# Layer-normed rotary attention, then an expert-choice gated feed-forward layer

A Trainium2 kernel in raw Bass, and a series of changes to it. Each change is traced through the code, then its result is given.

The kernel runs in two parts, each with one instruction stream per engine ordered by explicit semaphores. In `attention_part` the loop over blocks scores keys, exponentiates and sums values for block `b`, while 26 numbered side jobs prepare block `nxt` through the two PSUM banks `side[job % 2]`, and block `prev` is divided and projected. pe opens a job after a `side_free` count and dve drains it after a `side_full` count, both derived from the job's number. In `expert_part` each unit gathers 512 rows; pe computes gate and up products into `g_ps` and `u_ps` and the four down tiles into `rows_ps(t)`. act and dve split operands into high and low parts, dve scales the tiles into `y`, and pool scatters them into `out` with an add.

## The inputs

The reference program's inputs, by name, type and shape:

~~~text
L0_attn_x: float32 [8, 1024, 256]
L0_attn_ln_w: float32 [256]
L0_attn_ln_b: float32 [256]
L0_attn_Wq: float32 [256, 256]
L0_attn_bq: float32 [256]
L0_attn_Wk: float32 [256, 256]
L0_attn_bk: float32 [256]
L0_attn_Wv: float32 [256, 256]
L0_attn_bv: float32 [256]
L0_attn_Wo: float32 [256, 256]
L0_attn_bo: float32 [256]
L0_ffn_gate_w: float32 [256, 8]
L0_ffn_Wg: float32 [8, 256, 512]
L0_ffn_Wu: float32 [8, 256, 512]
L0_ffn_Wd: float32 [8, 512, 256]
~~~

## The kernel

This version passes the check below. Parts that the changes do not touch are left out, as marked.

~~~python
from contextlib import ExitStack
import concourse.bass as bass
import numpy as np
from concourse import mybir
ACT = mybir.ActivationFunctionType
ALU = mybir.AluOpType
AX_X = mybir.AxisListType.X
F32 = mybir.dt.float32
F32R = mybir.dt.float32r
BF16 = mybir.dt.bfloat16
U32 = mybir.dt.uint32
P = 128
LN_EPS = 1e-5
NHEAD = 16
NEXPERT = 8
DMA = 16
HPG = 4
KEYS_W = 32
NPART = 3
RUNS = (3, 2, 1)
SCORE_LIMIT = 78.0
VALUE_LIMIT = 32.0
class Tally:
    def __init__(self, sem, per):
        self.sem, self.per, self.base, self.count = sem, per, 0, 0
    def start(self, n):
        self.base, self.count = n * self.per, 0
    def mark(self, instruction):
        instruction.then_inc(self.sem, 1)
        self.count += 1
        assert self.count <= self.per
    def settle(self, eng, wait=None):
        if wait:
            wait(eng, self.sem, self.base + self.count)
        else:
            eng.wait_ge(self.sem, self.base + self.count)
    def end(self):
        assert self.count == self.per, (self.count, self.per)
def build(nc, x, ln_w, ln_b, wq_t, wk_t, wv_t, wo_t, bq, bk, bv, bo, gate_w, wg, wu, wd,
          cos, sin, ident, row0, heads, out):
    T, D = x.shape
    NB = 8
    S = T // NB
    TT = S // P
    DC = D // P
    HALF = S // 2
    HT = HALF // P
    HD = D // NHEAD
    HR = HD // 2
    NG = NHEAD // HPG
    KT = S // P
    STEPS = NG * 2 * KT
    ROWS = sum(RUNS) * HD
    SHIFT = ROWS
    FULL = ROWS + NPART
    SCALE = float(HD) ** -0.5
    E = NEXPERT
    CAP = 2 * S // E
    BE = NB * E
    F = wg.shape[2]
    FC = F // P
    q_dram = nc.dram_tensor("q_parts", (NB, NPART, 2, HR, NHEAD, S), BF16).ap()
    k_dram = nc.dram_tensor("k_parts", (NB, NPART, 2, HR, NHEAD, S), BF16).ap()
    shift_dram = nc.dram_tensor("shift_parts", (NB, NG, NPART, HPG * KT, P), BF16).ap()
    o_dram = nc.dram_tensor("o_sums", (NB, 2, NG, HPG, 2, HD, HALF), F32).ap()
    rec_dram = nc.dram_tensor("den_recs", (NB, 2, NHEAD, HALF), F32).ap()
    xn_dram = nc.dram_tensor("xn_rows", (T, D), F32).ap()
    outer = ExitStack()
    with outer:
        def sem(name):
            return outer.enter_context(nc.semaphore(name))
        def keep(name, shape, dt):
            return outer.enter_context(nc.sbuf_tensor(name, shape, dt))
# ... lines 74 to 82 left out
def attention_part(nc, ctx, g):
# ... lines 84 to 89 left out
    def sb(name, shape, dt=F32):
        return ctx.enter_context(nc.sbuf_tensor(name, shape, dt))
    def ps(name, shape):
        return ctx.enter_context(nc.psum_tensor(name, shape, F32))
    def sem(name):
        return ctx.enter_context(nc.semaphore(name))
    w_hi = [sb(f"w_hi{i}", [P, DC, D], F32R) for i in range(4)]
    w_lo = [sb(f"w_lo{i}", [P, DC, D], F32R) for i in range(4)]
    WQ, WK, WV, WO = range(4)
# ... lines 99 to 141 left out
    side = [ps(f"side{i}", [P, HALF]) for i in range(2)]
    const_in, weights_in = sem("const_in"), sem("weights_in")
    ones_set, zeros_set, heads_set, passed = sem("ones_set"), sem("zeros_set"), sem("heads_set"), sem("passed")
    const_set, weights_split, weights_high = sem("const_set"), sem("weights_split"), sem("weights_high")
# ... lines 146 to 159 left out
    o_out = [sem(f"o_out{i}") for i in range(2)]
    den_in, den_done, rec_out = sem("den_in"), sem("den_done"), sem("rec_out")
    sums_in, base_in, y_out = sem("sums_in"), sem("base_in"), sem("y_out")
    at_split, wo_done, y_ready = sem("at_split"), sem("wo_done"), sem("y_ready")
    aff_turned, top_copied = sem("aff_turned"), sem("top_copied")
    dve_n = Tally(sem("dve_n"), 2)
    dve_a = Tally(sem("dve_a"), 14)
    dve_b = Tally(sem("dve_b"), 4)
    dve_f = Tally(sem("dve_f"), 3)
    rotated, divided, sq_ready, v_peaked, bound_ready = (sem(n) for n in ("rotated", "divided", "sq_ready", "v_peaked", "bound_ready"))
    dve_d = Tally(sem("dve_d"), 4)
    dve_t = Tally(sem("dve_t"), 3 * CAP // 8)
    pool_a = Tally(sem("pool_a"), 4)
    HPC = P // HD
    CONSTS = 12
    JOB = ((0, 1, 2, 3, 4, 5, 6, 7, 8, 11), (9, 10, 12, 13, 14, 15, 16, 17, 18, 22))
    VJOB = (19, 20, 21, 23)
    V_AFTER = {(1, 8): (0, 1, 2), (1, 9): (3,)}
    PJOB = 24
    JOBS = PJOB + 2
    HJOBS = len(JOB[0])
    LIMIT = (SCORE_LIMIT / SCALE) ** 2
    LIMIT_BITS = int(np.float32(LIMIT).view(np.int32))
    QUARTERS = S // (2 * P)
    PARTS_DMA = 2 * DMA
    STACK_DMA = 2 * len(RUNS) * DMA
    HALF_STEPS = (((5, 6), (7, 8), (9, 10), (11, 12), (13, 14),
                   (15, 16, 17), (18, 19, 20), (21, 22, 23), (24, 25, 26), (31, 32)),
                  ((27, 28), (29, 30), (33, 34), (35, 36), (37, 38),
                   (39, 40, 41), (42, 43, 44), (45, 46, 47), (48, 49, 50), (56, 57)))
    V_STEPS = ((51, 51, 52), (52, 53, 53), (54, 54, 55), (57, 58, 58))
    PEAK_STEP = (60, 61)
    EXTRA_STEP = 54
    assert EXTRA_STEP % 3 == 0 and (STEPS - 1) % 3 == 0
    WO_STEPS = ((11, 12, 13), (14, 15, 16), (37, 38, 39), (40, 41, 42))
    NORM_STEP, ROUTER_STEP, AFFINITY_STEP = (2, 15), (15, 39), (18, 42)
    ROTARY_STEP, PARTS_STEP = ((21, 26), (45, 50)), ((25, 29), (46, 51))
    DEN_STEP, SPLIT_STEP = (3, 24), (9, 34)
    TOP_OPS = 3 * CAP // 8
    raw_weights = [probs[0][:, i, :].rearrange("p (c n) -> p c n", c=DC) for i in range(4)]
    def in_order():
        return sorted(((th, k) for th in range(2) for k in range(HJOBS)), key=lambda tk: JOB[tk[0]][tk[1]])
    def probs_of(s):
        return s % 3 if s < EXTRA_STEP else 1 if s == EXTRA_STEP else (s - EXTRA_STEP - 1) % 3
    def steps_since(s):
        return next(n for n in range(1, STEPS) if probs_of((s - n) % STEPS) == probs_of(s))
    def need(eng, s, value):
        if not isinstance(value, int) or value > 0:
            eng.wait_ge(s, value)
    def hold(eng, s, value):
        need(eng, s, value)
        if not isinstance(value, int):
            eng.sem_inc(passed, 1)
    def scores_wide(eng, b):
        hold(eng, bound_ready, b + 1)
        bits = bound[0:1, b:b + 1] if isinstance(b, int) else bound[0:1, bass.ds(b, 1)]
        return eng.value_load(bits.bitcast(mybir.dt.int32), min_val=0, max_val=2 ** 31 - 1) > LIMIT_BITS
    def passes_on(eng, *counts):
        for s, n in counts:
            eng.sem_inc(s, n)
    block = ctx.enter_context(nc.Block())
    @block.sync
    def _(sp):
        consts = ((ident_sb[:, :], g["ident"]), (row0_sb[:, :], g["row0"]),
# ... lines 224 to 231 left out
                  (bo_sb[:, :], g["bo"].partition_broadcast(P)))
        assert len(consts) == CONSTS
        for i, name in enumerate(("wq_t", "wk_t", "wv_t", "wo_t")):
            sp.dma_start(raw_weights[i], g[name].rearrange("(c p) n -> p c n", p=P)).then_inc(weights_in, DMA)
        for to, of in consts:
            sp.dma_start(to, of).then_inc(const_in, DMA)
        def load_stack(b, hg):
            par, heads, r = hg % 2, slice(hg * HPG, (hg + 1) * HPG), 0
# ... lines 240 to 248 left out
        def store_parts(n, th):
            hold(sp, parts_ready, 2 * n + th + 1)
            for src, dram in ((0, q_dram), (1, k_dram)):
                sp.dma_start(dram[n, :, :, :, :, th * HALF:(th + 1) * HALF].rearrange("p a i h n -> (i h) (p a) n"),
                             parts[src][:, :, :, :].rearrange("k p a n -> k (p a) n")).then_inc(parts_out, DMA)
# ... lines 254 to 264 left out
        def store_o(b, il):
            i = b * 2 * NG + il
            hold(sp, o_copied, i + 1)
            sp.dma_start(o_dram[b, il % 2, il // 2].rearrange("j w r n -> (j w r) n"),
                         o_sb[il % 2][:, :]).then_inc(o_out[il % 2], DMA)
# ... lines 270 to 279 left out
        def load_base(d):
            hold(sp, base_out, 2 * DMA * (d + 1))
            rows = out[bass.ds(d * S, S), :].rearrange("(t p) n -> p t n", p=P)
            sp.dma_start(base[:, :, :], rows).then_inc(base_in, DMA)
        def spread_rec(d, qh):
            hold(sp, den_done, 2 * d + qh + 1)
            sp.dma_start(rec_dram[d, qh].rearrange("h (c n) -> (h c) n", c=P // NHEAD), den_rec[:, :])\
              .then_inc(rec_out, DMA)
            hold(sp, rec_out, DMA * (2 * d + qh + 1))
            for c in range(DC):
                src = rec_dram[d, qh, c * HPC:(c + 1) * HPC].unsqueeze(1).to_broadcast([HPC, HD, HALF])
                sp.dma_start(rec[:, c, :], src).then_inc(sums_in, DMA)
        def store_y(d):
            rows = out[bass.ds(d * S, S), :].rearrange("(t p) n -> p t n", p=P)
            for hf in range(2):
                hold(sp, y_ready, QUARTERS * d + 2 * hf + 2)
                sp.dma_start(rows[:, hf * HT:(hf + 1) * HT, :], base[:, hf * HT:(hf + 1) * HT, :])\
                  .then_inc(y_out, DMA)
        def first_stack(n):
            hold(sp, parts_out, (n + 1) * 2 * PARTS_DMA)
            load_stack(n, 0)
        def attend(b, nxt, prev):
# ... lines 302 to 304 left out
            shift_rows(b, 0, wide)
            if prev is not None:
                store_o(prev, 2 * NG - 1)
                load_sums(prev, 0)
# ... lines 309 to 314 left out
            store_o(b, 1)
            if prev is not None:
                load_sums(prev, 1)
                spread_rec(prev, 1)
            store_o(b, 2)
            if nxt is not None:
                store_parts(nxt, 0)
            hold(sp, exp_done[1], b * STEPS + 4 * KT)
# ... lines 323 to 325 left out
            store_o(b, 4)
            if prev is not None:
                store_y(prev)
                hold(sp, y_out, 2 * DMA * (prev + 1))
            hold(sp, exp_done[1], b * STEPS + 6 * KT)
            shift_rows(b, 3, wide)
            store_o(b, 5)
            if nxt is not None:
                store_parts(nxt, 1)
                first_stack(nxt)
# ... lines 336 to 352 left out
    def _(pool):
# ... lines 354 to 357 left out
        def load_x(n, th):
            hold(pool, base_out, DMA * (2 * n + th))
            pool.dma_start(xin[:, :, :], x[bass.ds(n * S + th * HALF, HALF), :]
                           .rearrange("(t p) n -> p t n", p=P)).then_inc(x_in, DMA)
        def deviations(n, th):
            u = 2 * n + th
            pool_a.start(u)
            for stats_done, mv, ve, rstd, rstd_done in ((stats1_done, mv1, ve1, rstd1, rstd1_done),
                                                        (stats2_done, mv2, ve2, rstd2, rstd2_done)):
                hold(pool, stats_done, u + 1)
                pool_a.mark(pool.tensor_scalar(ve[:, :], mv[:, :, 1], LN_EPS, None, ALU.add))
                pool_a.settle(pool, hold)
                pool.tensor_tensor(rstd[:, :], ve[:, :], minus_half[:, :], ALU.pow).then_inc(rstd_done, 1)
        def base_rows(n, th):
            out_rows = xn_dram[bass.ds(n * S + th * HALF, HALF), :].rearrange("(t p) n -> p t n", p=P)
            pool.dma_start(out_rows, xn[:, :, :]).then_inc(xn_out, DMA)
            pool_a.mark(pool.tensor_tensor(xin[:, :, :], xin[:, :, :], xn[:, :, :], ALU.add))
            pool_a.settle(pool, hold)
            for t in range(HT):
                last = pool.tensor_tensor(xin[:, t, :], xin[:, t, :], bo_sb[:, :], ALU.add)
            pool_a.mark(last)
            pool_a.settle(pool, hold)
            to = out[bass.ds(n * S + th * HALF, HALF), :].rearrange("(t p) n -> p t n", p=P)
            pool.dma_start(to, xin[:, :, :]).then_inc(base_out, DMA)
            pool_a.end()
        def set_v(b, hg):
            hold(pool, pv_done, (b * NG + hg - 1) * 2 * KT)
            pool.tensor_copy(v_ones[hg % 2][:, :, :, 0:HD],
                             v_sb[:, :, hg * HPG * HD:(hg + 1) * HPG * HD]
                             .rearrange("p t (j d) -> p t j d", j=HPG)).then_inc(v_ones_ready, 1)
        def squares(n, th):
            hold(pool, rotated, 2 * n + th + 1)
            for i in range(4):
                last = pool.tensor_tensor(square[i][:, :], qk[i][:, :], qk[i][:, :], ALU.mult)
            last.then_inc(sq_ready, 1)
        def divide(d, qh):
            hold(pool, sums_in, (2 * d + qh + 1) * 2 * DC * DMA)
            pool.tensor_tensor(num[:, :, :], num[:, :, :], rec[:, :, :], ALU.mult).then_inc(divided, 1)
        def attend(b, nxt, prev):
            if nxt is not None:
                load_x(nxt, 0)
            set_v(b, 1)
            if nxt is not None:
                deviations(nxt, 0)
            if prev is not None:
                divide(prev, 0)
            if nxt is not None:
                base_rows(nxt, 0)
                load_x(nxt, 1)
            set_v(b, 2)
            if nxt is not None:
                deviations(nxt, 1)
                squares(nxt, 0)
                base_rows(nxt, 1)
            if prev is not None:
                divide(prev, 1)
            set_v(b, 3)
            if nxt is not None:
                squares(nxt, 1)
                hold(pool, side_free, nxt * JOBS + PJOB)
                set_v(nxt, 0)
        hold(pool, const_in, CONSTS * DMA)
        hold(pool, const_set, 3)
        deviations(0, 0)
        base_rows(0, 0)
        load_x(0, 1)
        deviations(0, 1)
        base_rows(0, 1)
        squares(0, 0)
        squares(0, 1)
        hold(pool, side_free, PJOB)
        set_v(0, 0)
        attend(0, 1, None)
        with pool.Fori(1, NB - 1) as b:
            attend(b, b + 1, b - 1)
        attend(NB - 1, None, NB - 2)
        divide(NB - 1, 0)
        divide(NB - 1, 1)
        hold(pool, base_out, 2 * DMA * NB)
        hold(pool, xn_out, 2 * DMA * NB)
    @block.scalar
    def _(act):
        def router(n, th):
            act.wait_ge(side_free, n * JOBS + JOB[th][4] + 1)
            act.activation(lg_exp[:, :, :], lg[:, :, :], ACT.Exp).then_inc(lg_exped, 1)
        def attend(b, nxt, prev):
            for s in range(STEPS):
                at = b * STEPS + s
                for i in range(2):
                    act.wait_ge(qk_done[i], at + 1)
                    if i == 0:
                        need(act, pv_done, at - steps_since(s) + 1)
                    act.activation(probs[probs_of(s)][:, 2 * i:2 * i + 2, :], score[i][:, :, :], ACT.Exp,
                                   scale=SCALE).then_inc(exp_done[i], 1)
                if nxt is not None and s in ROUTER_STEP:
                    router(nxt, ROUTER_STEP.index(s))
        act.wait_ge(weights_in, 4 * DMA)
        for i in range(4):
            act.copy(w_hi[i][:, :, :], raw_weights[i]).then_inc(weights_high, 1)
        router(0, 0)
        router(0, 1)
        act.wait_ge(weights_split, 1)
        attend(0, 1, None)
        with act.Fori(1, NB - 1) as b:
            attend(b, b + 1, b - 1)
        attend(NB - 1, None, NB - 2)
    @block.tensor
    def _(pe):
        def open_side(n, job):
            need(pe, side_free, n * JOBS + job - 1)
            return side[job % 2]
        def half_job(n, th, k, piece):
            u, job = 2 * n + th, JOB[th][k]
            cols = slice(th * HALF, (th + 1) * HALF)
            bank = open_side(n, job) if piece == 0 else side[job % 2]
            if k < 4:
                src, ready, c = ((xn, xn_ready), (z, z_ready))[k // 2] + (k % 2,)
                pe.wait_ge(ready, u + 1)
                for t in range(piece * HT // 2, (piece + 1) * HT // 2):
                    last = pe.transpose(bank[:, t * P:(t + 1) * P], src[:, t, c * P:(c + 1) * P], ident_sb[:, :])
            elif k == 4:
                for t in range(piece * HT // 2, (piece + 1) * HT // 2):
                    for c in range(DC):
                        last = pe.matmul(bank[:, t * E:(t + 1) * E], xnT[:, c, t * P:(t + 1) * P],
                                         gate_sb[:, c, :], start=c == 0, stop=c == DC - 1)
            elif k == 9:
                pe.wait_ge(sq_ready, u + 1)
                for a in range(2):
                    last = pe.matmul(bank[piece * KEYS_W:(piece + 1) * KEYS_W, :], heads_bf[:, :],
                                     square[2 * piece + a][:, :], start=a == 0, stop=a == 1)
            else:
                w, a = ((WQ, 0), (WQ, 1), (WK, 0), (WK, 1))[k - 5]
                pe.wait_ge(zn_ready, u + 1)
                wt, zt = PASSES(w)[piece]
                for c in range(DC):
                    last = pe.matmul(bank[:, :], wt[:, c, a * P:(a + 1) * P], zt[:, c, cols],
                                     start=piece == 0 and c == 0, stop=piece == 2 and c == DC - 1)
            if piece == len(HALF_STEPS[th][k]) - 1:
                last.then_inc(side_full, 1)
        TILE_PASSES = (((0, 0), (0, 1)), ((0, 2), (1, 0)), ((1, 1), (1, 2)))
        def PASSES(w):
            return (w_hi[w], zn_hi), (w_lo[w], zn_hi), (w_hi[w], zn_lo)
        def v_job(n, pair, piece):
            job = VJOB[pair]
            bank = open_side(n, job) if piece == 0 else side[job % 2]
            pe.wait_ge(zn_ready, 2 * n + 2)
            for t2, i in TILE_PASSES[piece]:
                t, (wt, zt) = 2 * pair + t2, PASSES(WV)[i]
                for c in range(DC):
                    last = pe.matmul(bank[:, t2 * D:(t2 + 1) * D], zt[:, c, t * P:(t + 1) * P], wt[:, c, :],
                                     start=i == 0 and c == 0, stop=i == 2 and c == DC - 1)
            if piece == 2:
                last.then_inc(side_full, 1)
        def peak_job(n, i):
            bank = open_side(n, PJOB + i)
            if i == 0:
                pe.wait_ge(side_free, n * JOBS + PJOB)
            else:
                pe.wait_ge(v_peaked, n + 1)
            for c in range(2):
                last = pe.transpose(bank[0:1, c * P:(c + 1) * P], peaks[:, 2 * i + c:2 * i + c + 1], ident_sb[:, :])
            last.then_inc(side_full, 1)
        def wo_job(d, quarter, piece):
            pe.wait_ge(at_split, QUARTERS * d + quarter + 1)
            if piece == 0 and quarter > 0:
                pe.wait_ge(y_ready, QUARTERS * d + quarter)
            hi, lo = at_hi[quarter % 2], at_lo[quarter % 2]
            for t, i in TILE_PASSES[piece]:
                at, wt = ((hi, w_hi[WO]), (lo, w_hi[WO]), (hi, w_lo[WO]))[i]
                for c in range(DC):
                    last = pe.matmul(wo_ps[:, t, :], at[:, c, t * P:(t + 1) * P], wt[:, c, :],
                                     start=i == 0 and c == 0, stop=i == 2 and c == DC - 1)
            if piece == 2:
                last.then_inc(wo_done, 1)
        def maxima(b, hg, at):
            u, n = b * NG + hg, HPG * KT
            par = hg % 2
            for i in range(2):
                need(pe, exp_done[i], at)
            for k in range(n):
                j, t = k // KT, k % KT
# ... lines 539 to 559 left out
        def turn_affinities():
            pe.wait_ge(aff_done, 2 * NB)
            pe.wait_ge(side_free, NB * JOBS)
            for t in range(TT):
                last = pe.transpose(side[t // HT][0:BE, (t % HT) * P:(t % HT + 1) * P], affinity[:, t, :],
                                    ident_sb[:, :])
            last.then_inc(aff_turned, 1)
        def attend(b, nxt, prev):
            wide = scores_wide(pe, b)
            for s in range(STEPS):
# ... lines 570 to 605 left out
                elif s == 0:
                    turn_affinities()
        pe.wait_ge(const_in, CONSTS * DMA)
        pe.wait_ge(weights_split, 1)
        pe.wait_ge(const_set, 3)
# ... lines 611 to 631 left out
    def _(dve):
# ... lines 633 to 640 left out
        def scaled(to, src, mv, rstd, ready=None):
            for t in range(HT):
                last = dve.tensor_scalar(to[:, t, :], src[:, t, :], mv[:, t, 0:1], rstd[:, t:t + 1],
                                         ALU.subtract, ALU.mult)
            last.then_inc(ready, 1)
        def norm1(n, th):
            u = 2 * n + th
            dve_n.start(u)
            dve.wait_ge(x_in, DMA * (u + 1))
            stats_of(n, xin, mv1, stats1_done)
        def norm2(n, th):
            u = 2 * n + th
            dve.wait_ge(rstd1_done, u + 1)
            need(dve, xn_out, DMA * u)
            scaled(xn, xin, mv1, rstd1, xn_ready)
            dve.wait_ge(xn_ready, u + 1)
            stats_of(n, xn, mv2, stats2_done)
        def norm3(n, th):
            dve.wait_ge(rstd2_done, 2 * n + th + 1)
            scaled(z, xn, mv2, rstd2, z_ready)
            dve_n.end()
        def take(n, job):
            dve.wait_ge(side_full, n * JOBS + job + 1)
            return side[job % 2]
        def turned_x(n, th, c):
            job = JOB[th][c]
            bank = take(n, job)
            dve.tensor_copy(xnT[:, c, :], bank[:, :]).then_inc(side_free, 1)
        def turned_z(n, th, c):
            bank = take(n, JOB[th][2 + c])
            dve.tensor_scalar(znT[:, c, :], bank[:, :], lnw_sb[:, c:c + 1], lnb_sb[:, c:c + 1],
                              ALU.mult, ALU.add).then_inc(side_free, 1)
            if c == DC - 1:
                cols = slice(th * HALF, (th + 1) * HALF)
                dve_a.start(2 * n + th)
                dve.wait_ge(side_free, n * JOBS + JOB[th][3] + 1)
                dve_a.mark(dve.tensor_copy(zn_hi[:, :, cols], znT[:, :, :]))
                dve_a.settle(dve)
                dve.tensor_tensor(zn_lo[:, :, cols], znT[:, :, :], zn_hi[:, :, cols], ALU.subtract)\
                   .then_inc(zn_ready, 1)
        def logits(n, th):
            bank = take(n, JOB[th][4])
            view = bank[:, 0:HT * E].rearrange("p (t e) -> p t e", e=E)
            dve_a.mark(dve.tensor_reduce(lg_max[:, :], view, AX_X, ALU.max))
            dve_a.settle(dve)
            dve.tensor_tensor(lg[:, :, :], view, lg_max[:, :].unsqueeze(2).to_broadcast([P, HT, E]),
                              ALU.subtract).then_inc(side_free, 1)
# ... lines 688 to 698 left out
        def biased(n, th, k):
            bank = take(n, JOB[th][5 + k])
            bias = (bq_sb, bk_sb)[k // 2]
            dve.tensor_scalar(qk[k][:, :], bank[:, :], bias[:, k % 2:k % 2 + 1], None, ALU.add)\
               .then_inc(side_free, 1)
        def rotary(n, th, s):
            cols = slice(th * HALF, (th + 1) * HALF)
            dve.wait_ge(side_free, n * JOBS + JOB[th][6 + 2 * s] + 1)
            a, b, t = qk[2 * s], qk[2 * s + 1], rot
            for i, (v, tab) in enumerate(((a, cos_sb), (b, sin_sb), (a, sin_sb), (b, cos_sb))):
# ... lines 709 to 717 left out
        def norm_peaks(n, th):
            bank = take(n, JOB[th][9])
            dve.tensor_reduce(peaks[0:2 * KEYS_W, th:th + 1], bank[0:2 * KEYS_W, :], AX_X, ALU.max)\
               .then_inc(side_free, 1)
        def value_peaks(n):
            dve.wait_ge(side_free, n * JOBS + PJOB)
            for i, op in enumerate((ALU.max, ALU.min)):
                last = dve.tensor_reduce(peaks[:, 2 + i:3 + i], v_sb[:, :, :].rearrange("p t d -> p (t d)"), AX_X, op)
            last.then_inc(v_peaked, 1)
# ... lines 727 to 772 left out
        def values(n, pair):
            bank = take(n, VJOB[pair])
            if pair == 0:
                need(dve, v_ones_ready, NG * n)
            for t in range(2):
                last = dve.tensor_tensor(v_sb[:, 2 * pair + t, :], bank[:, t * D:(t + 1) * D], bv_sb[:, :], ALU.add)
            last.then_inc(side_free, 1)
# ... lines 780 to 790 left out
        def copy_o(b, il):
            i = b * 2 * NG + il
            dve.wait_ge(pv_done, (i + 1) * KT)
            need(dve, o_out[il % 2], (b * NG + il // 2) * DMA)
            dve.tensor_copy(o_sb[il % 2][:, :], o_ps[:, :]).then_inc(o_copied, 1)
        def invert(d, qh):
            dve.wait_ge(den_in, (2 * d + qh + 1) * DMA)
            dve.reciprocal(den_rec[:, :], den[:, :]).then_inc(den_done, 1)
# ... lines 799 to 811 left out
        def add_base(d, quarter):
            dve.wait_ge(wo_done, QUARTERS * d + quarter + 1)
            rows = base[:, 2 * quarter:2 * quarter + 2, :]
            dve.tensor_tensor(rows, wo_ps[:, :, :], rows, ALU.add).then_inc(y_ready, 1)
# ... lines 816 to 834 left out
        def affinities_in():
            dve.wait_ge(aff_turned, 1)
            for half in range(2):
                last = dve.tensor_copy(top_scores[:, half * HALF:(half + 1) * HALF], side[half][0:BE, :])
            last.then_inc(top_copied, 1)
            dve.wait_ge(top_copied, 1)
            dve_t.start(0)
# ... lines 842 to 851 left out
        def attend(b, nxt, prev):
            wide = scores_wide(dve, b)
            for s in range(STEPS):
# ... lines 855 to 864 left out
                if prev is not None:
                    if s in DEN_STEP:
                        invert(prev, DEN_STEP.index(s))
                    if s in SPLIT_STEP:
                        for i in range(2):
                            quarter_split(prev, 2 * SPLIT_STEP.index(s) + i)
                    for quarter in range(QUARTERS):
                        if WO_STEPS[quarter][-1] == s:
                            add_base(prev, quarter)
                if nxt is not None:
                    for th, at in enumerate(NORM_STEP):
                        if s == at:
# ... lines 877 to 917 left out
        norm3(0, 0)
        dve.wait_ge(const_in, CONSTS * DMA)
        dve.tensor_copy(heads_bf[:, :], heads_sb[:, :]).then_inc(heads_set, 1)
        dve.wait_ge(zeros_set, 2)
        for th, k in in_order():
# ... lines 923 to 929 left out
            if k == 5:
                affinities(0, th)
            if th == 0 and k in (4, 5, 7):
                (norm1, norm2, norm3)[(k - 3) // 2](0, 1)
        value_peaks(0)
# ... lines 935 to 947 left out
def expert_part(nc, ctx, g):
    (T, D, NB, S, DC, E, CAP, BE, F, FC) = (g[k] for k in "T D NB S DC E CAP BE F FC".split())
    out, xn_dram, wg, wu, wd = (g[k] for k in "out xn_dram wg wu wd".split())
    ident_sb, row0_sb, top_gate, top_row = (g[k] for k in "ident_sb row0_sb top_gate top_row".split())
    SLOTS = 4 * P
    ST = SLOTS // P
    HALVES = CAP // P
    UNITS = NB * HALVES // ST
    COLS = NB * HALVES
    def sb(name, shape, dt=F32):
        return ctx.enter_context(nc.sbuf_tensor(name, shape, dt))
    def ps(name, shape):
        return ctx.enter_context(nc.psum_tensor(name, shape, F32))
    def sem(name):
        return ctx.enter_context(nc.semaphore(name))
# ... lines 963 to 966 left out
    gates_flat = gates_all[:, :, :, :].rearrange("p e b h -> p (e b h)")
    rows_now = [sb(f"rows_now{i}", [P, ST], U32) for i in range(UNITS)]
    shapes = ([P, DC, F], [P, DC, F], [P, FC, D])
    w_raw = [sb(f"w_raw{i}", s) for i, s in enumerate(shapes)]
    w_hi = [[sb(f"we_hi{k}{i}", s, F32R) for i, s in enumerate(shapes)] for k in range(2)]
    w_lo = [[sb(f"we_lo{k}{i}", s, F32R) for i, s in enumerate(shapes)] for k in range(2)]
    GATE, UP, DOWN = range(3)
    WEIGHTS = len(shapes)
    xs = [sb(f"xs{i}", [P, ST, D]) for i in range(2)]
    x_hi, x_lo = sb("x_hi", [P, DC, SLOTS], F32R), sb("x_lo", [P, DC, SLOTS], F32R)
    silu = [sb(f"silu{i}", [P, SLOTS]) for i in range(2)]
    h = [sb(f"h{i}", [P, SLOTS]) for i in range(2)]
    h_hi, h_lo = sb("h_hi", [P, FC, SLOTS], F32R), sb("h_lo", [P, FC, SLOTS], F32R)
    y = [[sb(f"y{i}{t}", [P, D]) for t in range(ST)] for i in range(2)]
    g_ps = [ps(f"g_ps{i}", [P, SLOTS]) for i in range(2)]
    u_ps = [ps(f"u_ps{i}", [P, SLOTS]) for i in range(2)]
    xt_ps = [ps(f"xt_ps{i}", [P, SLOTS]) for i in range(DC)]
    d_ps = [ps(f"d_ps{i}", [P, SLOTS]) for i in range(2)]
    def rows_ps(t):
        return (d_ps[0], d_ps[1], g_ps[(FC - 1) % 2], u_ps[(FC - 1) % 2])[t][:, 0:D]
    row_cast, row_added, top_turned, top_spread = (
        sem(n) for n in ("row_cast", "row_added", "top_turned", "top_spread"))
    w_in, w_high, w_split = sem("w_in"), sem("w_high"), sem("w_split")
    rows_set = sem("rows_set")
    gathered = [sem(f"gathered{i}") for i in range(2)]
    scattered = [sem(f"scattered{i}") for i in range(UNITS)]
    xt_full, x_high, x_split = sem("xt_full"), sem("x_high"), sem("x_split")
    gate_full, up_full, silu_done, h_done, h_high, h_split = (
        sem(n) for n in ("gate_full", "up_full", "silu_done", "h_done", "h_high", "h_split"))
    down_full, y_scaled = sem("down_full"), sem("y_scaled")
    passed = sem("passed_e")
    def need(eng, s, value):
        if not isinstance(value, int) or value > 0:
            eng.wait_ge(s, value)
    def hold(eng, s, value):
        need(eng, s, value)
        if not isinstance(value, int):
            eng.sem_inc(passed, 1)
    def experts(eng, pair):
        pair(0, False)
        with eng.Fori(1, E // 2 - 1) as p:
            pair(p, False)
        pair(E // 2 - 1, True)
    block = ctx.enter_context(nc.Block())
    @block.sync
    def _(sp):
        def load(e):
            for raw, dram in zip(w_raw, (wg, wu, wd)):
                sp.dma_start(raw[:, :, :], dram[e].rearrange("(c p) n -> p c n", p=P)).then_inc(w_in, DMA)
        def pair(p, last):
            for k in range(2):
                if not (last and k == 1):
                    hold(sp, w_split, WEIGHTS * (2 * p + k + 1))
                    load(2 * p + k + 1)
        load(0)
        experts(sp, pair)
    @block.gpsimd
    def _(pool):
        def gather(e, bp, par):
            unit = UNITS * e + bp
            need(pool, scattered[bp], ST * DMA * e)
            hold(pool, xt_full, DC * (unit - 1))
            pool.tensor_copy(rows_now[bp][:, :], rows_flat[:, bass.ds(e * COLS + bp * ST, ST)]).then_inc(rows_set, 1)
            hold(pool, rows_set, unit + 1)
            for t in range(ST):
                pool.indirect_dma_start(xs[par][:, t, :], None, xn_dram[:, :],
                                        bass.IndirectOffsetOnAxis(ap=rows_now[bp][:, t:t + 1], axis=0))\
                    .then_inc(gathered[par], DMA)
        def scatter(e, bp, par):
            unit = UNITS * e + bp
            for t in range(ST):
                hold(pool, y_scaled, ST * unit + t + 1)
                pool.indirect_dma_start(out[:, :], bass.IndirectOffsetOnAxis(ap=rows_now[bp][:, t:t + 1], axis=0),
                                        y[par][t][:, :], None, compute_op=ALU.add)\
                    .then_inc(scattered[bp], DMA)
        def pair(p, last):
            for k in range(2):
                for bp in range(UNITS):
                    e, n = 2 * p + k, k * UNITS + bp
                    if not (last and n == 2 * UNITS - 1):
                        gather(e + (bp + 1) // UNITS, (bp + 1) % UNITS, (n + 1) % 2)
                    scatter(e, bp, n % 2)
# ... lines 1049 to 1051 left out
        for bp in range(UNITS):
            pool.wait_ge(scattered[bp], ST * DMA * E)
    @block.scalar
    def _(act):
        def split_w(e, k, m):
            act.wait_ge(w_in, 3 * DMA * (e + 1))
            act.copy(w_hi[k][m][:, :, :], w_raw[m][:, :, :]).then_inc(w_high, 1)
        def turned(unit):
            for c in range(DC):
                act.wait_ge(xt_full, DC * unit + c + 1)
                act.copy(x_hi[:, c, :], xt_ps[c][:, :]).then_inc(x_high, 1)
        def high(unit, f):
            act.wait_ge(h_done, FC * unit + f + 1)
            act.copy(h_hi[:, f, :], h[f % 2][:, :]).then_inc(h_high, 1)
        def pair(p, last):
            for k in range(2):
                for bp in range(UNITS):
                    unit = UNITS * (2 * p + k) + bp
                    for f in range(FC):
                        act.wait_ge(gate_full, FC * unit + f + 1)
                        act.activation(silu[f % 2][:, :], g_ps[f % 2][:, :], ACT.Silu).then_inc(silu_done, 1)
                        if f > 0:
                            high(unit, f - 1)
                    high(unit, FC - 1)
                    if not (last and k == 1 and bp == UNITS - 1):
                        turned(unit + 1)
                    if bp < WEIGHTS and not (last and k == 1):
                        split_w(2 * p + k + 1, 1 - k, bp)
        turned(0)
        for m in range(WEIGHTS):
            split_w(0, 0, m)
        experts(act, pair)
    @block.tensor
    def _(pe):
        def turn(unit, par):
            pe.wait_ge(gathered[par], ST * DMA * ((unit - par) // 2 + 1) if isinstance(unit, int)
                       else (unit - par) * (ST * DMA // 2) + ST * DMA)
            for c in range(DC):
                need(pe, x_split, DC * unit + c - 1)
                for t in range(ST):
                    last = pe.transpose(xt_ps[c][:, t * P:(t + 1) * P], xs[par][:, t, c * P:(c + 1) * P], ident_sb[:, :])
                last.then_inc(xt_full, 1)
        def gate_up(unit, k):
            pe.wait_ge(x_split, DC * unit + DC)
            for f in range(FC):
                need(pe, h_done, FC * unit + f - 1)
                if f == (FC - 1) % 2:
                    need(pe, y_scaled, ST * unit)
                for w, bank, full in ((GATE, g_ps, gate_full), (UP, u_ps, up_full)):
                    for i, (wt, xt) in enumerate(((w_hi, x_hi), (w_lo, x_hi), (w_hi, x_lo))):
                        for c in range(DC):
                            last = pe.matmul(bank[f % 2][:, :], wt[k][w][:, c, f * P:(f + 1) * P], xt[:, c, :],
                                             start=i == 0 and c == 0, stop=i == 2 and c == DC - 1)
                    last.then_inc(full, 1)
        def down(unit, k):
            def part(t, fs):
                for f in fs:
                    pe.wait_ge(h_split, FC * unit + f + 1)
                    for i, (ht, wt) in enumerate(((h_hi, w_hi), (h_lo, w_hi), (h_hi, w_lo))):
                        last = pe.matmul(rows_ps(t), ht[:, f, t * P:(t + 1) * P], wt[k][DOWN][:, f, :],
                                         start=i == 0 and f == 0, stop=i == 2 and f == FC - 1)
                return last
            for t in range(2):
                need(pe, y_scaled, ST * (unit - 1) + t + 1)
                part(t, range(FC - 1))
            for t in range(2):
                part(t, (FC - 1,)).then_inc(down_full, 1)
            for t in range(2, ST):
                part(t, range(FC)).then_inc(down_full, 1)
        def pair(p, last):
            for k in range(2):
                for bp in range(UNITS):
                    e, n = 2 * p + k, k * UNITS + bp
                    unit = UNITS * e + bp
                    if bp == 0:
                        pe.wait_ge(w_split, WEIGHTS * (e + 1))
                    gate_up(unit, k)
                    if not (last and n == 2 * UNITS - 1):
                        turn(unit + 1, (n + 1) % 2)
                    down(unit, k)
        pe.wait_ge(row_added, 1)
        for i, src in enumerate((row_f, top_gate)):
            for half in range(HALVES):
                last = pe.transpose(d_ps[i][:, half * BE:(half + 1) * BE], src[:, half * P:(half + 1) * P],
                                    ident_sb[0:BE, 0:BE])
        last.then_inc(top_turned, 1)
# ... lines 1138 to 1140 left out
    def _(dve):
        def split_w(e, k, m):
            dve.wait_ge(w_high, WEIGHTS * e + m + 1)
            dve.tensor_tensor(w_lo[k][m][:, :, :], w_raw[m][:, :, :], w_hi[k][m][:, :, :], ALU.subtract)\
               .then_inc(w_split, 1)
        def turned(unit):
            for c in range(DC):
                dve.wait_ge(x_high, DC * unit + c + 1)
                dve.tensor_tensor(x_lo[:, c, :], xt_ps[c][:, :], x_hi[:, c, :], ALU.subtract).then_inc(x_split, 1)
        def low(unit, f):
            dve.wait_ge(h_high, FC * unit + f + 1)
            dve.tensor_tensor(h_lo[:, f, :], h[f % 2][:, :], h_hi[:, f, :], ALU.subtract).then_inc(h_split, 1)
        def pair(p, last):
            for k in range(2):
                for bp in range(UNITS):
                    e, n = 2 * p + k, k * UNITS + bp
                    unit = UNITS * e + bp
                    for f in range(FC):
                        dve.wait_ge(silu_done, FC * unit + f + 1)
                        dve.wait_ge(up_full, FC * unit + f + 1)
                        need(dve, h_split, FC * unit + f - 1)
                        dve.tensor_tensor(h[f % 2][:, :], u_ps[f % 2][:, :], silu[f % 2][:, :], ALU.mult)\
                           .then_inc(h_done, 1)
                        if f > 0:
                            low(unit, f - 1)
                    low(unit, FC - 1)
                    if not (last and n == 2 * UNITS - 1):
                        turned(unit + 1)
                    need(dve, scattered[(bp - 2) % UNITS], ST * DMA * (e + (bp >= 2)))
                    for t in range(ST):
                        dve.wait_ge(down_full, ST * unit + t + 1)
                        dve.tensor_scalar(y[n % 2][t][:, :], rows_ps(t),
                                          gates_flat[:, bass.ds(e * COLS + bp * ST + t, 1)], None, ALU.mult)\
                           .then_inc(y_scaled, 1)
                    if bp < WEIGHTS and not (last and k == 1):
                        split_w(e + 1, 1 - k, bp)
        dve.tensor_copy(row_f[:, :], top_row[:, :]).then_inc(row_cast, 1)
        dve.wait_ge(row_cast, 1)
        dve.tensor_scalar(row_f[:, :], row_f[:, :], row0_sb[:, :], None, ALU.add).then_inc(row_added, 1)
        dve.wait_ge(top_turned, 1)
        for i, to in enumerate((rows_all, gates_all)):
            for half in range(HALVES):
                dve.tensor_copy(to[:, :, :, half], d_ps[i][:, half * BE:(half + 1) * BE]
                                .rearrange("p (b e) -> p e b", e=E)).then_inc(top_spread, 1)
        dve.wait_ge(top_spread, 2 * HALVES)
        turned(0)
        for m in range(WEIGHTS):
            split_w(0, 0, m)
        experts(dve, pair)
def kernel(**inputs):
    import numpy as np
# ... lines 1192 to 1194 left out
    NB, S, D = x.shape
    HD = D // NHEAD
# ... lines 1197 to 1199 left out
    def columns(v):
        return v.reshape(-1, P).T
    arrays = {
        "x": x.reshape(NB * S, D),
# ... lines 1204 to 1217 left out
    args = {k: nc.dram_tensor(f"in_{k}", v.shape, mybir.dt.from_np(v.dtype), kind="ExternalInput").ap()
            for k, v in arrays.items()}
    out = nc.dram_tensor("out_0", (NB * S, D), F32, kind="ExternalOutput").ap()
    build(nc, **args, out=out)
    r = run(nc, [{f"in_{k}": v for k, v in arrays.items()}], core_ids=[0])
    return r.results[0]["out_0"].reshape(NB, S, D)
~~~

## The check

Each version is built for the chip and then run in the instruction-level simulator with its race detector on. The run must end, and the outputs must be finite and agree with the reference within bounds. A version can fail by a data race (a PSUM bank conflict among them), a semaphore race, a deadlock, NaN or inf, wrong values, a read of memory that it has not written, or a refusal by the build. The simulator fills memory that was never written with NaN and refuses most reads of bytes that still belong to an earlier tile.

## Change 1, to the kernel above

~~~diff
--- before.py
+++ after.py
@@ -982,8 +982,6 @@
     u_ps = [ps(f"u_ps{i}", [P, SLOTS]) for i in range(2)]
     xt_ps = [ps(f"xt_ps{i}", [P, SLOTS]) for i in range(DC)]
     d_ps = [ps(f"d_ps{i}", [P, SLOTS]) for i in range(2)]
-    def rows_ps(t):
-        return (d_ps[0], d_ps[1], g_ps[(FC - 1) % 2], u_ps[(FC - 1) % 2])[t][:, 0:D]
     row_cast, row_added, top_turned, top_spread = (
         sem(n) for n in ("row_cast", "row_added", "top_turned", "top_spread"))
     w_in, w_high, w_split = sem("w_in"), sem("w_high"), sem("w_split")
@@ -991,8 +989,8 @@
     gathered = [sem(f"gathered{i}") for i in range(2)]
     scattered = [sem(f"scattered{i}") for i in range(UNITS)]
     xt_full, x_high, x_split = sem("xt_full"), sem("x_high"), sem("x_split")
-    gate_full, up_full, silu_done, h_done, h_high, h_split = (
-        sem(n) for n in ("gate_full", "up_full", "silu_done", "h_done", "h_high", "h_split"))
+    gu_full, silu_done, h_done, h_high, h_split = (
+        sem(n) for n in ("gu_full", "silu_done", "h_done", "h_high", "h_split"))
     down_full, y_scaled = sem("down_full"), sem("y_scaled")
     passed = sem("passed_e")
     def need(eng, s, value):
@@ -1068,7 +1066,7 @@
                 for bp in range(UNITS):
                     unit = UNITS * (2 * p + k) + bp
                     for f in range(FC):
-                        act.wait_ge(gate_full, FC * unit + f + 1)
+                        act.wait_ge(gu_full, FC * unit + f + 1)
                         act.activation(silu[f % 2][:, :], g_ps[f % 2][:, :], ACT.Silu).then_inc(silu_done, 1)
                         if f > 0:
                             high(unit, f - 1)
@@ -1095,28 +1093,27 @@
             pe.wait_ge(x_split, DC * unit + DC)
             for f in range(FC):
                 need(pe, h_done, FC * unit + f - 1)
-                if f == (FC - 1) % 2:
-                    need(pe, y_scaled, ST * unit)
-                for w, bank, full in ((GATE, g_ps, gate_full), (UP, u_ps, up_full)):
+                for w, bank in ((GATE, g_ps), (UP, u_ps)):
                     for i, (wt, xt) in enumerate(((w_hi, x_hi), (w_lo, x_hi), (w_hi, x_lo))):
                         for c in range(DC):
                             last = pe.matmul(bank[f % 2][:, :], wt[k][w][:, c, f * P:(f + 1) * P], xt[:, c, :],
                                              start=i == 0 and c == 0, stop=i == 2 and c == DC - 1)
-                    last.then_inc(full, 1)
+                last.then_inc(gu_full, 1)
         def down(unit, k):
             def part(t, fs):
                 for f in fs:
                     pe.wait_ge(h_split, FC * unit + f + 1)
                     for i, (ht, wt) in enumerate(((h_hi, w_hi), (h_lo, w_hi), (h_hi, w_lo))):
-                        last = pe.matmul(rows_ps(t), ht[:, f, t * P:(t + 1) * P], wt[k][DOWN][:, f, :],
+                        last = pe.matmul(d_ps[t % 2][:, 0:D], ht[:, f, t * P:(t + 1) * P], wt[k][DOWN][:, f, :],
                                          start=i == 0 and f == 0, stop=i == 2 and f == FC - 1)
                 return last
             for t in range(2):
-                need(pe, y_scaled, ST * (unit - 1) + t + 1)
+                need(pe, y_scaled, ST * unit + t - 1)
                 part(t, range(FC - 1))
             for t in range(2):
                 part(t, (FC - 1,)).then_inc(down_full, 1)
             for t in range(2, ST):
+                pe.wait_ge(y_scaled, ST * unit + t - 1)
                 part(t, range(FC)).then_inc(down_full, 1)
         def pair(p, last):
             for k in range(2):
@@ -1157,7 +1154,6 @@
                     unit = UNITS * e + bp
                     for f in range(FC):
                         dve.wait_ge(silu_done, FC * unit + f + 1)
-                        dve.wait_ge(up_full, FC * unit + f + 1)
                         need(dve, h_split, FC * unit + f - 1)
                         dve.tensor_tensor(h[f % 2][:, :], u_ps[f % 2][:, :], silu[f % 2][:, :], ALU.mult)\
                            .then_inc(h_done, 1)
@@ -1166,14 +1162,14 @@
                     low(unit, FC - 1)
                     if not (last and n == 2 * UNITS - 1):
                         turned(unit + 1)
+                    if bp < WEIGHTS and not (last and k == 1):
+                        split_w(e + 1, 1 - k, bp)
                     need(dve, scattered[(bp - 2) % UNITS], ST * DMA * (e + (bp >= 2)))
                     for t in range(ST):
                         dve.wait_ge(down_full, ST * unit + t + 1)
-                        dve.tensor_scalar(y[n % 2][t][:, :], rows_ps(t),
+                        dve.tensor_scalar(y[n % 2][t][:, :], d_ps[t % 2][:, 0:D],
                                           gates_flat[:, bass.ds(e * COLS + bp * ST + t, 1)], None, ALU.mult)\
                            .then_inc(y_scaled, 1)
-                    if bp < WEIGHTS and not (last and k == 1):
-                        split_w(e + 1, 1 - k, bp)
         dve.tensor_copy(row_f[:, :], top_row[:, :]).then_inc(row_cast, 1)
         dve.wait_ge(row_cast, 1)
         dve.tensor_scalar(row_f[:, :], row_f[:, :], row0_sb[:, :], None, ALU.add).then_inc(row_added, 1)
~~~

The change drops `rows_ps` so all four `down` tiles use `d_ps[t % 2]`, merges `gate_full` and `up_full` into `gu_full`, and moves dve's `split_w` earlier. Two things are to be checked: whether each `down` write to `d_ps` waits on the `y_scaled` count of that bank's previous read, and whether `gu_full` with `silu_done` orders every read of `g_ps` and `u_ps` after its matmuls.

With `ST` 4 and u for `unit`, pe waits for `y_scaled` at 4u - 1, 4u, 4u + 1 and 4u + 2 before tiles 0 to 3. dve's read of tile `t` brings the count to 4u + t + 1. The four waits thus cover tiles 2 and 3 of unit u - 1 and tiles 0 and 1 of unit u, each the previous tenant of its bank. In unit 0 `need` skips -1 and 0; there dve waits for `top_spread` before `turned(0)`, whose `x_split` pe awaits. dve's earlier `split_w` needs act's `w_high`, which follows `turned(unit + 1)`; pe issues those transposes before `down(unit)`, so no circle forms. `w_lo[1 - k]` has no reader left there, since this unit's `silu_done` follows its `gu_full`, which pe raises after `down(unit - 1)`.

`gu_full` rises on the last UP matmul. Matmuls complete in program order, by the Trainium skill's "TensorE: Matmul & The Clock Gate", so both banks are full. act's `Silu` waits for it, and dve's product waits for `silu_done`, which follows. A bank is reopened after `h_done` counts product `f - 2`, and across units `down` has waited for every `h_split`, so both reads are over.

Verdict: it passes the check.

Result: the version passed the check.

## Change 2, to the kernel above

~~~diff
--- before.py
+++ after.py
@@ -172,7 +172,7 @@
     pool_a = Tally(sem("pool_a"), 4)
     HPC = P // HD
     CONSTS = 12
-    JOB = ((0, 1, 2, 3, 4, 5, 6, 7, 8, 11), (9, 10, 12, 13, 14, 15, 16, 17, 18, 22))
+    JOB = ((0, 1, 2, 3, 4, 5, 6, 7, 8, 13), (9, 10, 11, 12, 14, 15, 16, 17, 18, 22))
     VJOB = (19, 20, 21, 23)
     V_AFTER = {(1, 8): (0, 1, 2), (1, 9): (3,)}
     PJOB = 24
@@ -184,17 +184,17 @@
     PARTS_DMA = 2 * DMA
     STACK_DMA = 2 * len(RUNS) * DMA
     HALF_STEPS = (((5, 6), (7, 8), (9, 10), (11, 12), (13, 14),
-                   (15, 16, 17), (18, 19, 20), (21, 22, 23), (24, 25, 26), (31, 32)),
-                  ((27, 28), (29, 30), (33, 34), (35, 36), (37, 38),
+                   (15, 16, 17), (18, 19, 20), (21, 22, 23), (24, 25, 26), (35, 36)),
+                  ((27, 28), (29, 30), (31, 32), (33, 34), (37, 38),
                    (39, 40, 41), (42, 43, 44), (45, 46, 47), (48, 49, 50), (56, 57)))
     V_STEPS = ((51, 51, 52), (52, 53, 53), (54, 54, 55), (57, 58, 58))
     PEAK_STEP = (60, 61)
     EXTRA_STEP = 54
     assert EXTRA_STEP % 3 == 0 and (STEPS - 1) % 3 == 0
-    WO_STEPS = ((11, 12, 13), (14, 15, 16), (37, 38, 39), (40, 41, 42))
+    WO_STEPS = ((11, 12, 13), (14, 15, 16), (40, 41, 42), (43, 44, 45))
     NORM_STEP, ROUTER_STEP, AFFINITY_STEP = (2, 15), (15, 39), (18, 42)
     ROTARY_STEP, PARTS_STEP = ((21, 26), (45, 50)), ((25, 29), (46, 51))
-    DEN_STEP, SPLIT_STEP = (3, 24), (9, 34)
+    DEN_STEP, SPLIT_STEP = (3, 24), (9, 35)
     TOP_OPS = 3 * CAP // 8
     raw_weights = [probs[0][:, i, :].rearrange("p (c n) -> p c n", c=DC) for i in range(4)]
     def in_order():
@@ -416,9 +416,9 @@
                 squares(nxt, 1)
                 hold(pool, side_free, nxt * JOBS + PJOB)
                 set_v(nxt, 0)
-        hold(pool, const_in, CONSTS * DMA)
         hold(pool, const_set, 3)
         deviations(0, 0)
+        hold(pool, const_in, CONSTS * DMA)
         base_rows(0, 0)
         load_x(0, 1)
         deviations(0, 1)
~~~

The change renumbers three entries of `JOB`, shifts steps in `HALF_STEPS`, `WO_STEPS` and `SPLIT_STEP`, and moves pool's `const_in` hold after `deviations(0, 0)`. Two things are to be checked: whether `HALF_STEPS` issues side jobs in the order `JOB` numbers them for `side_full` and `side_free`, and whether `deviations(0, 0)` touches only data that is ready without the `const_in` hold.

By step, the new `HALF_STEPS` places job 8 at 24 to 26, job 9 at 27 and 28, 10 at 29 and 30, 11 at 31 and 32, 12 at 33 and 34, 13 at 35 and 36, and 14 at 37 and 38. Step order equals number order. `open_side` waits for `n * 26 + job - 1` drained jobs and `take` for `n * 26 + job + 1` filled ones, so each wait counts only jobs already issued, and the bank's last job, `job - 2`, is drained. `norm_peaks` of half 0 at job 13 still precedes job 15, where `biased` rewrites `qk[0]`. Among the output pieces, the split at 35 precedes 40, and `add_base` of quarter 2 at 42 precedes quarter 3 at 43.

`deviations(0, 0)` reads `mv1`, `mv2` and `minus_half`. The first two come behind `stats1_done` and `stats2_done`; the hold on `const_set` still stands ahead. `minus_half` is no argument of `build`, so `const_in` does not deliver it. dve runs `norm3(0, 0)` before its own `const_in` wait. `base_rows`, which reads `bo_sb`, follows the moved hold.

Verdict: it passes the check.

Result: the version passed the check.

## Change 3, to the kernel above

~~~diff
--- before.py
+++ after.py
@@ -1112,7 +1112,7 @@
                                          start=i == 0 and f == 0, stop=i == 2 and f == FC - 1)
                 return last
             for t in range(2):
-                need(pe, y_scaled, ST * (unit - 1) + t + 1)
+                need(pe, y_scaled, ST * unit + t - 1)
                 part(t, range(FC - 1))
             for t in range(2):
                 part(t, (FC - 1,)).then_inc(down_full, 1)
~~~

The change replaces the `y_scaled` count that `down` waits for before its first two tiles, `ST * (unit - 1) + t + 1`, with `ST * unit + t - 1`. Two things are to be checked: whether the new count covers the previous unit's read of `d_ps[t]`, and whether dve can reach that count without anything pe issues only after this wait.

In the code shown, `down` puts tiles 0 and 1 into `d_ps[0]` and `d_ps[1]`, and tiles 2 and 3 into a `g_ps` and a `u_ps` bank. With `ST` 4 and u for `unit`, dve's read of tile `t` of unit u - 1 brings `y_scaled` to 4(u - 1) + t + 1 = 4u + t - 3. The new wait asks for 4u + t - 1, two more, so the previous read of `d_ps[t]` is covered. For unit 0 the values are -1 and 0 and `need` skips them. There dve's copies out of `d_ps` are counted by `top_spread` before `turned(0)`, whose `x_split` `gate_up(0)` awaits.

The new counts are 4u - 1 and 4u. pe runs `gate_up(unit)` before `down(unit)`, and at `f == (FC - 1) % 2`, which occurs once in `range(FC)`, it already waits for `y_scaled` at `ST * unit`, that is 4u. dve gets there from `down_full` of unit u - 1, raised by the earlier `down`, and from the scatter of unit u - 3. When pe arrives at the changed line, both counts have already been reached, so the line adds no new dependency.

Verdict: it passes the check.

Result: the version passed the check.

## Change 4, on top of change 2

~~~diff
--- before.py
+++ after.py
@@ -172,7 +172,7 @@
     pool_a = Tally(sem("pool_a"), 4)
     HPC = P // HD
     CONSTS = 12
-    JOB = ((0, 1, 2, 3, 4, 5, 6, 7, 8, 13), (9, 10, 11, 12, 14, 15, 16, 17, 18, 22))
+    JOB = ((0, 1, 2, 3, 4, 5, 6, 7, 8, 11), (9, 10, 12, 13, 14, 15, 16, 17, 18, 22))
     VJOB = (19, 20, 21, 23)
     V_AFTER = {(1, 8): (0, 1, 2), (1, 9): (3,)}
     PJOB = 24
~~~

The change sets `JOB` back to 11 for the first half's last job and 12 and 13 for two second-half jobs, keeping the current `HALF_STEPS`. Two things are to be checked: whether pe's `open_side` and dve's `take` can both reach their `side_free` and `side_full` counts in the order `HALF_STEPS` issues jobs, and whether each `side[job % 2]` bank is drained before its next job writes it.

`HALF_STEPS` puts half 1's entry 2 at steps 31 and 32, entry 3 at 33 and 34, and half 0's last entry at 35 and 36. Under the new `JOB` these are jobs 12, 13 and 11, so 12 and 13 are issued before 11. In block 1, with `JOBS` 26, block 0 and jobs 0 to 10 give 37 filled and drained jobs. pe opens job 12 at `side_free` 26 + 11 = 37, which is met, and its fill brings `side_full` to 38.

At step 33 pe opens job 13 and waits for `side_free` at 26 + 12 = 38. The drain that would supply it is `turned_z` for job 12, whose `take` waits for `side_full` at 26 + 13 = 39. The 39th fill must come from pe, either job 13, where pe stands, or job 11, two steps further on. dve waits for pe at 38 of 39 and pe waits for dve at 37 of 38.

The banks themselves are safe up to here: job 12 writes `side[0]`, whose previous user, job 10, is among the 37 drained. Neither engine can go on.

Verdict: it deadlocks.

Result: the version deadlocked.

~~~text
DeadlockException: Deadlock detected!
simulate(): machine quiescent with 10 timeline(s) still parked — deadlock:
  Core 0: PE waits for DVE, DVE waits for PE.
  The program has branches, so an instruction said to be still to come may never run.
  Core 0: PE is stuck at I-3241 (EventSemaphore, just before kernel.py:477): side_free (Sem119) is 37 and must be >= 38. DVE I-7922 (TensorScalarPtr, kernel.py:671) would add 1, but DVE is stuck at it; 40 more instructions would add to it.
  Core 0: DVE is stuck at I-7922 (TensorScalarPtr, kernel.py:671): side_full (Sem118) is 38 and must be >= 39. PE I-3260 (Matmult, kernel.py:477) would add 1, but comes 14 instructions after I-3241, where PE is stuck; 39 more instructions would add to it.
[cut]
~~~
